# Ordering of the TensorE accumulation banks against the VectorE row sums in a hand-synchronised recurrent convolution kernel with fused group norm

A Trainium2 kernel in raw Bass, reviewed for correctness before it was run.

## The reference

~~~python
import numpy as np
import jax
import jax.numpy as jnp
def _softmax(x, axis=-1):
    return jax.nn.softmax(x, axis=axis)
def _gelu(x):
    return jax.nn.gelu(x, approximate=True)
def _silu(x):
    return jax.nn.silu(x)
def _sigmoid(x):
    return jax.nn.sigmoid(x)
def _layernorm(x, axis=-1, eps=1e-05):
    m = jnp.mean(x, axis=axis, keepdims=True)
    v = jnp.var(x, axis=axis, keepdims=True)
    return (x - m) / jnp.sqrt(v + eps)
def _scatter_add(tgt, idx, src, axis=0):
    return tgt.at[idx].add(src)
def _segment_sum(src, seg, n):
    return jax.ops.segment_sum(src, seg, n)
kernel_name = 'mk_conv_preact_d1_conv_nchw2048_r2_a66e94'
def setup_inputs(seed: int=0):
    np.random.seed(seed)
    _w = jnp.asarray
    def _rec_inputs():
        import jax
        import jax.numpy as jnp
        _gk = jax.random.key(seed)
        x = -9.26e-05 + 0.9999 * jax.random.normal(jax.random.fold_in(_gk, 1), (4, 1024, 48, 48), jnp.float32)
        return x
    x = _rec_inputs()
    def _L0_conv_setup():
        import jax, jax.numpy as jnp
        import numpy as np
        N, C, H, WD = (4, 1024, 48, 48)
        KH = 9
        key = jax.random.key(seed)
        k1, k2, k3 = jax.random.split(key, 3)
        fea = jax.random.normal(k1, (N, C, H, WD), dtype=jnp.float32)
        W = jax.random.normal(k2, (C, C, KH, 1), dtype=jnp.float32) * 0.01
        b = jax.random.normal(k3, (C,), dtype=jnp.float32) * 0.01
        return {'fea': fea, 'W': W, 'b': b}
    _L0_conv_all = _L0_conv_setup()
    _L0_conv_in = {k: v for k, v in _L0_conv_all.items() if k in ('W', 'b')}
    del _L0_conv_all
    return {'x': x, 'L0_conv_W': _L0_conv_in['W'], 'L0_conv_b': _L0_conv_in['b']}
def reference(x, L0_conv_W, L0_conv_b):
    import jax
    import jax.numpy as jnp
    def _L0_conv_ref(fea, W, b):
        import jax, jax.numpy as jnp
        import numpy as np
        N, C, H, WD = (4, 1024, 48, 48)
        KH = 9
        kh = W.shape[2]
        Wm = W[:, :, (kh - 1) // 2, 0]
        bb = b[None, :, None]
        def step(carry, x):
            new = jax.nn.relu(jnp.einsum('oc,ncw->now', Wm, carry) + bb) + x
            return (new, new)
        xs = jnp.moveaxis(fea, 2, 0)
        _, ys = jax.lax.scan(step, xs[0], xs[1:])
        down = jnp.concatenate([xs[:1], ys], axis=0)
        _, ys2 = jax.lax.scan(step, down[-1], down[:-1], reverse=True)
        stack = jnp.concatenate([ys2, down[-1:]], axis=0)
        return jnp.moveaxis(stack, 0, 2)
    def _gn(v, G=32, eps=1e-05):
        B_, C_, H_, W_ = v.shape
        g = v.reshape(B_, G, C_ // G, H_, W_)
        m = jnp.mean(g, axis=(2, 3, 4), keepdims=True)
        s = jnp.var(g, axis=(2, 3, 4), keepdims=True)
        return ((g - m) / jnp.sqrt(s + eps)).reshape(v.shape)
    def _ln_c(v, eps=1e-06):
        m = jnp.mean(v, axis=1, keepdims=True)
        s = jnp.var(v, axis=1, keepdims=True)
        return (v - m) / jnp.sqrt(s + eps)
    def _ln_t(v, eps=1e-05):
        m = jnp.mean(v, axis=-1, keepdims=True)
        s = jnp.var(v, axis=-1, keepdims=True)
        return (v - m) / jnp.sqrt(s + eps)
    def _to_tokens(v):
        B_, C_, H_, W_ = v.shape
        return v.reshape(B_, C_, H_ * W_).transpose(0, 2, 1)
    def _from_tokens(t, like):
        B_, C_, H_, W_ = like.shape
        return t.transpose(0, 2, 1).reshape(B_, C_, H_, W_)
    x = x + _L0_conv_ref(_gn(x), L0_conv_W, L0_conv_b)
    return x
_drawn_inputs = setup_inputs
def setup_inputs(seed=0):
    import zlib
    import numpy as np
    out = dict(_drawn_inputs(seed))
    spreads = {}
    factors = {'L0_conv_b': 8.0}
    for name, (base, spread) in spreads.items():
        noise = np.random.default_rng([zlib.crc32(name.encode()), seed]).standard_normal(out[name].shape)
        drawn = base * np.exp(spread * noise) if base else spread * noise
        out[name] = jnp.asarray(drawn.astype(out[name].dtype))
    for name, factor in factors.items():
        out[name] = (out[name] * factor).astype(out[name].dtype)
    return out
~~~

## The kernel before

This version failed with a data race:

~~~text
PsumBankConflict: PSUM bank conflict (core 0): PE WRITE(bank1) and the earlier DVE READ(bank1) both use PSUM bank 1, partitions 0-31, and nothing orders them: the earlier instruction is DVE instruction #262 and engine PE is only synchronized with DVE instructions through #261. Two engines may not access one 2048-byte PSUM bank within the same 32-partition quadrant at the same time, reads included and whether or not their bytes overlap (here partitions 0-127 on DVE and 0-127 on PE): the bank is one single-ported RAM per partition and the hardware does not arbitrate. On trn2 the NEFF runs to completion and NRT reports TRAINIUM_NC_ERROR_TYPE_PSUM_COLLISION (NRT_EXEC_COMPLETED_WITH_ERR, code 1004), a colliding read can return corrupted data and a colliding Activation or DVE write is mostly dropped; measured for every pairing of a PE write, an Activation read or write and a DVE read or write in one block, clean across quadrants and across banks. Order the two with a semaphore wait, or put them on different banks. (neuron-cc's scheduler fences such pairs, in a pass concourse does not run; Tile serializes the accesses to each PSUM bank.)
Prior Instruction I-3272 : DVE TensorTensor out=[dt.float32@area1_set+8960:[[12288, 128], [1, 256]]] in=[dt.float32@bank1_set+256:[[512, 128], [1, 256]], dt.float32@bias_sb_set+768:[[1024, 128], [1, 256]]] op=AluOpType.add  update:S[sum_ready]++1
[cut]
~~~

~~~python
from contextlib import ExitStack
import numpy as np
import concourse.bass as bass
from concourse import mybir
from concourse.alu_op_type import AluOpType as ALU
F32 = mybir.dt.float32
F32R = mybir.dt.float32r
ACT = mybir.ActivationFunctionType
P = 128
K = 8
C = 1024
H = 48
NI = 4
CHUNKS = 3
Q = 64
HALF = 512
PIECE = 256
PIECES = 4
GN_GROUP = 32
NG = C // GN_GROUP
GN_EPS = 1e-5
BN_DIM = 6
TILE_PAIRS = 12
TILES = 6
COL_CHUNKS = 4
LAST_CHUNKS = 8
A_SLOTS = 6
A_OWN = 4
Y_SLOTS = 4
T_BANKS = 6
X_SLOTS = 4
ROWS = H - 1
STEPS = CHUNKS * ROWS * 2
G = STEPS // 2
V_POOL = 5
MEMBERS = ((0, 1), (2, 0), (1, 2))
TAKEN = (0, 2, 1)
HOMES = ((3, 1), (2, 0), (1, 2))
SLOTS = 4
UNITS = ((0, 0), (1, 0), (2, 0), (3, 0), (0, 1), (1, 1), (4, 0), (5, 0), (6, 0), (7, 0),
         (2, 1), (3, 1), (4, 1), (5, 1), (6, 1), (7, 1))
TURN_AFTER = {2: (1, 2), 4: (1, 3), 12: (0, 0), 14: (0, 1)}
def steps_of(g):
    lower, upper = MEMBERS[g % 3]
    t = {(2 * g) % 3: 2 * g, (2 * g + 1) % 3: 2 * g + 1}
    return ((lower, t[lower] // 3), (upper, t[upper] // 3))
def is_up(step):
    return step >= ROWS
def row_of(step):
    return 2 * ROWS - 1 - step if is_up(step) else step + 1
def maker(chunk, row):
    if row == 0:
        return (0, chunk) if chunk < 2 else (1, 1)
    g = (3 * (row - 1) + chunk) // 2
    return g + 2, MEMBERS[g % 3].index(chunk)
def build(nc, x_seq, w_t, bias, down_seq, out_seq):
    with ExitStack() as ctx:
        def sb(name, shape, dt=F32):
            return ctx.enter_context(nc.sbuf_tensor(name, shape, dt))
        def sem(name):
            return ctx.enter_context(nc.semaphore(name))
        w_hi = sb("w_hi", [P, K, C], F32R)
        w_lo = sb("w_lo", [P, K, C], F32R)
        st_hi = sb("st_hi", [P, K, SLOTS, Q], F32R)
        st_lo = sb("st_lo", [P, K, SLOTS, Q], F32R)
        area = [sb(f"area{a}", [P, TILE_PAIRS * C]) for a in range(2)]
        a_ring = sb("a_ring", [P, A_OWN * C])
        bias_sb = sb("bias_sb", [P, C])
        bn = sb("bn", [P, NG, TILES * BN_DIM])
        ident = sb("ident", [P, P])
        group_avg = sb("group_avg", [P, P])
        ones = sb("ones", [P, P])
        block_a = sb("block_a", [P, Q])
        block_b = sb("block_b", [P, Q])
        moments = sb("moments", [P, NG, 2])
        delta = sb("delta", [P, NG])
        spread = sb("spread", [P, NG])
        gn_mean = sb("gn_mean", [P, NG])
        gn_var = sb("gn_var", [P, NG])
        gn_root = sb("gn_root", [P, NG])
        gn_std = sb("gn_std", [P, NG])
        gn_rstd = sb("gn_rstd", [P, NG])
        eps = sb("eps", [P, 1])
        table_probe = sb("table_probe", [P, 1])
        bank = [ctx.enter_context(nc.psum_tensor(f"bank{b}", [P, HALF], F32)) for b in range(8)]
        stat_tile = [a[:, :].rearrange("p (j e) -> p j e", j=TILE_PAIRS) for a in area]
        w_raw = [area[0][:, k * C:(k + 1) * C] for k in range(K)]
        def late(i):
            return area[1][:, i * C:(i + 1) * C]
        y_tile = [late(i) for i in range(Y_SLOTS)]
        x_tile = [late(Y_SLOTS + i) for i in range(X_SLOTS)]
        summed = late(Y_SLOTS + X_SLOTS)
        a_tile = [a_ring[:, i * C:(i + 1) * C] for i in range(A_OWN)]
        a_tile += [late(Y_SLOTS + X_SLOTS + 1 + i) for i in range(A_SLOTS - A_OWN)]
        first_x = late(Y_SLOTS + X_SLOTS + 1 + A_SLOTS - A_OWN)
        def acc(half):
            return bank[half]
        def turned(yt, m):
            return bank[2 + (PIECES * yt + m // 2) % T_BANKS][:, (m % 2) * P:(m % 2 + 1) * P]
        def turned_piece(yt, j, lo, hi):
            b = bank[2 + (PIECES * yt + j) % T_BANKS]
            return b[:, 0:PIECE].rearrange("p (m s c) -> p m s c", m=2, s=2)[:, :, lo:hi, :]
        def cols(j):
            return slice(j * PIECE, (j + 1) * PIECE)
        def home(st, yt, j):
            if yt < 2:
                return st[:, 2 * j:2 * j + 2, (0, 2)[yt]:(2, 3)[yt], :]
            lower, upper = HOMES[(yt - 2) % 3]
            if lower < upper:
                return st[:, 2 * j:2 * j + 2, lower:upper + 1, :]
            return st[:, 2 * j:2 * j + 2, lower:(upper - 1 if upper else None):upper - lower, :]
        def halves(yt):
            return (1, 2) if yt == 1 else (0, 2)
        def stationary(st, g, k):
            first = TAKEN[g % 3]
            return st[:, k, first:first + 2, :].rearrange("p s c -> p (s c)")
        def per_group(tile):
            return tile.rearrange("p (i e) -> p i e", e=GN_GROUP)
        def table(t):
            return t[:, :].unsqueeze(2).broadcast_to([P, NG, GN_GROUP])
        stat_loaded = [[sem(f"stat_loaded{a}_{c}") for c in range(COL_CHUNKS)] for a in range(2)]
        last_loaded = [sem(f"last_loaded{c}") for c in range(LAST_CHUNKS)]
        first_loaded = [sem(f"first_loaded{i}") for i in range(2)]
        bias_loaded = sem("bias_loaded")
        w_loaded = [sem(f"w_loaded{k}") for k in range(K)]
        a_loaded = [sem(f"a_loaded{i}") for i in range(A_SLOTS)]
        x_loaded = [sem(f"x_loaded{i}") for i in range(X_SLOTS)]
        d_stored = [sem(f"d_stored{i}") for i in range(Y_SLOTS)]
        out_stored = [sem(f"out_stored{i}") for i in range(X_SLOTS)]
        w_hi_ready = sem("w_hi_ready")
        w_lo_ready = sem("w_lo_ready")
        w_lo_rest_ready = sem("w_lo_rest_ready")
        stats_done = sem("stats_done")
        const_ready = sem("const_ready")
        mask_step = sem("mask_step")
        mask_ready = sem("mask_ready")
        bn_step = sem("bn_step")
        moments_ready = sem("moments_ready")
        mean_summed = sem("mean_summed")
        spread_ready = sem("spread_ready")
        var_summed = sem("var_summed")
        std_ready = sem("std_ready")
        gn_ready = sem("gn_ready")
        p1_centred = sem("p1_centred")
        p1_ready = sem("p1_ready")
        first_centred = sem("first_centred")
        centred = sem("centred")
        xn_ready = sem("xn_ready")
        acc_ready = sem("acc_ready")
        sum_ready = sem("sum_ready")
        y_ready = sem("y_ready")
        t_ready = sem("t_ready")
        hi_ready = sem("hi_ready")
        lo_ready = sem("lo_ready")
        out_ready = sem("out_ready")
        def y_count(g, j):
            return PIECES * (g + 1) + j + 1
        def t_count(yt, j):
            return PIECES * yt + j + 1
        downs = [[not is_up(s) for _, s in steps_of(g)] for g in range(G)]
        stored_rows = {0: (0, 1), 1: (1,)}
        for g in range(G):
            stored_rows[g + 2] = tuple(i for i in range(2) if downs[g][i] and row_of(steps_of(g)[i][1]) < H - 1)
        d_count, so_far = {}, [0] * Y_SLOTS
        for yt in range(G + 2):
            so_far[yt % Y_SLOTS] += 16 * len(stored_rows[yt])
            d_count[yt] = so_far[yt % Y_SLOTS]
        made_out = {}
        for g in range(G):
            made_out[g] = tuple(i for i in range(2) if not downs[g][i] or row_of(steps_of(g)[i][1]) == H - 1)
        outs = [g for g in range(G) if made_out[g]]
        norms = [g for g in range(G) if any(downs[g])]
        assert outs[0] == 69 and all(len(made_out[g]) == 2 for g in outs) and norms == list(range(71))
        def load_step(g):
            made = [maker(c, row_of(s))[0] - 2 for c, s in steps_of(g) if is_up(s)]
            return max([g - A_SLOTS] + [m + 1 for m in made])
        def seq(chunk, row):
            return CHUNKS * row + chunk
        def half(tile, i):
            return tile[i * Q:(i + 1) * Q, :]
        block = ctx.enter_context(nc.Block())
        @block.sync
        def _(sp):
            def load_addend(g):
                for i, (c, s) in enumerate(steps_of(g)):
                    if is_up(s):
                        yt = maker(c, row_of(s))[0]
                        sp.wait_ge(d_stored[yt % Y_SLOTS], d_count[yt])
                        rows = down_seq[seq(c, row_of(s)), :, :]
                    else:
                        rows = x_seq[seq(c, row_of(s)), :, :]
                    sp.dma_start(half(a_tile[g % A_SLOTS], i), rows).then_inc(a_loaded[g % A_SLOTS], 16)
            def stat_source(i, lo, hi):
                j0 = 2 * TILE_PAIRS * i
                return x_seq[j0:j0 + 2 * TILE_PAIRS, :, lo:hi].rearrange("(j t) q e -> (t q) j e", t=2)
            for i in range(TILES - 1):
                for c in range(COL_CHUNKS):
                    if i >= 2:
                        sp.wait_ge(stats_done, (i - 2) * COL_CHUNKS + c + 1)
                    lo, hi = c * C // COL_CHUNKS, (c + 1) * C // COL_CHUNKS
                    sp.dma_start(stat_tile[i % 2][:, :, lo:hi], stat_source(i, lo, hi)
                                 ).then_inc(stat_loaded[i % 2][c], 16)
            for g in range(A_OWN):
                load_addend(g)
            for c in range(LAST_CHUNKS):
                if c % 2 == 0:
                    sp.wait_ge(stats_done, (TILES - 3) * COL_CHUNKS + c // 2 + 1)
                lo, hi = c * C // LAST_CHUNKS, (c + 1) * C // LAST_CHUNKS
                sp.dma_start(stat_tile[1][:, :, lo:hi], stat_source(TILES - 1, lo, hi)).then_inc(last_loaded[c], 16)
            sp.wait_ge(stats_done, (TILES - 1) * COL_CHUNKS)
            for k in range(K):
                sp.dma_start(w_raw[k], w_t[k]).then_inc(w_loaded[k], 16)
            sp.wait_ge(stats_done, (TILES - 1) * COL_CHUNKS + LAST_CHUNKS)
            for i, (yt, c) in enumerate(((0, 0), (0, 1), (1, 0), (1, 2))):
                dst = y_tile[0] if yt == 0 else first_x
                sp.dma_start(half(dst, i % 2), x_seq[c, :, :]).then_inc(first_loaded[yt], 16)
            for g in range(A_OWN, A_SLOTS):
                load_addend(g)
            sp.wait_ge(y_ready, PIECES)
            for i, c in enumerate((0, 1)):
                sp.dma_start(down_seq[c, :, :], half(y_tile[0], i)).then_inc(d_stored[0], 16)
            sp.wait_ge(p1_ready, 1)
            sp.dma_start(down_seq[2, :, :], half(y_tile[1], 1)).then_inc(d_stored[1], 16)
            def store_out(g):
                sp.wait_ge(out_ready, outs.index(g) + 1)
                for i, (c, s) in enumerate(steps_of(g)):
                    sp.dma_start(out_seq[seq(c, row_of(s)), :, :], half(x_tile[g % X_SLOTS], i)
                                 ).then_inc(out_stored[g % X_SLOTS], 16)
            for g in range(G):
                sp.wait_ge(y_ready, y_count(g, PIECES - 1))
                for i in stored_rows[g + 2]:
                    c, s = steps_of(g)[i]
                    yt = g + 2
                    sp.dma_start(down_seq[seq(c, row_of(s)), :, :], half(y_tile[yt % Y_SLOTS], i)
                                 ).then_inc(d_stored[yt % Y_SLOTS], 16)
                for to in range(g, min(G, g + A_SLOTS + 1)):
                    if to >= A_SLOTS and load_step(to) == g:
                        load_addend(to)
                if g - 1 in outs:
                    store_out(g - 1)
                to = g + 2
                if to in outs:
                    before = outs.index(to) // X_SLOTS
                    if before:
                        sp.wait_ge(out_stored[to % X_SLOTS], 32 * before)
                    for i, (c, s) in enumerate(steps_of(to)):
                        sp.dma_start(half(x_tile[to % X_SLOTS], i), x_seq[seq(c, row_of(s)), :, :]
                                     ).then_inc(x_loaded[to % X_SLOTS], 16)
            store_out(G - 1)
            for i in range(X_SLOTS):
                sp.wait_ge(out_stored[i], 32 * len([g for g in outs if g % X_SLOTS == i]))
        @block.gpsimd
        def _(pool):
            pool.memset(ones[:, :], 1.0).then_inc(mask_step, 1)
            pool.memset(block_a[:, :], 1.0 / GN_GROUP).then_inc(mask_step, 1)
            pool.memset(block_b[:, :], 1.0 / GN_GROUP).then_inc(mask_step, 1)
            pool.wait_ge(mask_step, 3)
            pool.affine_select(out=ident[:, :], in_=ones[:, :], pattern=[[-1, P]], compare_op=ALU.is_equal,
                               fill=0.0, base=0, channel_multiplier=1).then_inc(mask_ready, 1)
            def of_images(tile, pattern, base, mult):
                v = tile[:, :].rearrange("p (n w) -> p n w", n=NI)
                return pool.affine_select(out=v, in_=v, pattern=pattern, compare_op=ALU.is_ge, fill=0.0,
                                          base=base, channel_multiplier=mult)
            w = Q // NI
            of_images(block_a, [[-w, NI], [0, w]], 0, 1).then_inc(mask_step, 1)
            of_images(block_b, [[-w, NI], [0, w]], -Q, 1).then_inc(mask_step, 1)
            pool.wait_ge(mask_step, 5)
            of_images(block_a, [[w, NI], [0, w]], w - 1, -1).then_inc(mask_step, 1)
            of_images(block_b, [[w, NI], [0, w]], Q + w - 1, -1).then_inc(mask_step, 1)
            pool.wait_ge(mask_step, 7)
            for i in range(2):
                pool.tensor_tensor(group_avg[:, i * Q:(i + 1) * Q], block_a[:, :], block_b[:, :],
                                   ALU.add).then_inc(mask_ready, 1)
            for k in range(V_POOL):
                pool.wait_ge(w_hi_ready, k + 1)
                pool.tensor_tensor(w_lo[:, k, :], w_raw[k], w_hi[:, k, :].bitcast(F32),
                                   ALU.subtract).then_inc(w_lo_ready, 1)
            pool.wait_ge(gn_ready, 1)
            def normalise(g):
                pool.wait_ge(a_loaded[g % A_SLOTS], 32 * (g // A_SLOTS + 1))
                parts = Q * sum(downs[g])
                assert downs[g][0]
                t = per_group(a_tile[g % A_SLOTS])[0:parts]
                pool.tensor_tensor(t, t, table(gn_mean)[0:parts], ALU.subtract).then_inc(centred, 1)
                pool.wait_ge(centred, g + 1)
                pool.tensor_tensor(t, t, table(gn_rstd)[0:parts], ALU.mult).then_inc(xn_ready, 1)
            def first_tile():
                pool.wait_ge(first_loaded[1], 32)
                pool.tensor_tensor(per_group(y_tile[1]), per_group(first_x), table(gn_mean),
                                   ALU.subtract).then_inc(p1_centred, 1)
                pool.wait_ge(p1_centred, 1)
                pool.tensor_tensor(per_group(y_tile[1]), per_group(y_tile[1]), table(gn_rstd),
                                   ALU.mult).then_inc(p1_ready, 1)
            def output(g):
                n = outs.index(g)
                pool.wait_ge(x_loaded[g % X_SLOTS], 32 * (n // X_SLOTS + 1))
                pool.wait_ge(y_ready, y_count(g, PIECES - 1))
                t = x_tile[g % X_SLOTS]
                pool.tensor_tensor(t, t, y_tile[(g + 2) % Y_SLOTS], ALU.add).then_inc(out_ready, 1)
            first_tile()
            for g in norms:
                normalise(g)
            for g in outs:
                output(g)
        @block.scalar
        def _(act):
            act.dma_start(bias_sb[:, :], bias[0:1, :].broadcast_to([P, C])).then_inc(bias_loaded, 16)
            act.wait_ge(const_ready, 1)
            act.activation(table_probe[:, :], eps[:, 0:1], ACT.Sqrt)
            for k in range(2):
                act.wait_ge(w_loaded[k], 16)
                act.activation(w_hi[:, k, :], w_raw[k], ACT.Copy).then_inc(w_hi_ready, 1)
            act.wait_ge(var_summed, 1)
            act.activation(gn_std[:, :], bank[7][:, 0:NG], ACT.Sqrt, bias=eps[:, 0:1]).then_inc(std_ready, 1)
            for k in range(2, K):
                act.wait_ge(w_loaded[k], 16)
                act.activation(w_hi[:, k, :], w_raw[k], ACT.Copy).then_inc(w_hi_ready, 1)
            def split_hi(yt, j):
                act.wait_ge(t_ready, t_count(yt, j))
                act.activation(home(st_hi, yt, j), turned_piece(yt, j, *halves(yt)), ACT.Copy).then_inc(hi_ready, 1)
            for yt in range(G + 1):
                for j in range(PIECES):
                    split_hi(yt, j)
        @block.vector
        def _(dve):
            dve.memset(eps[:, :], GN_EPS).then_inc(const_ready, 1)
            def group_stats(i, lo, hi):
                for n in range(lo, hi):
                    final = dve.bn_stats(bn[:, n, i * BN_DIM:(i + 1) * BN_DIM],
                                         stat_tile[i % 2][:, :, n * GN_GROUP:(n + 1) * GN_GROUP])
                return final
            for i in range(TILES - 1):
                for c in range(COL_CHUNKS):
                    dve.wait_ge(stat_loaded[i % 2][c], 16 * (i // 2 + 1))
                    group_stats(i, c * NG // COL_CHUNKS, (c + 1) * NG // COL_CHUNKS).then_inc(stats_done, 1)
            def group_moments(c):
                dve.wait_ge(stats_done, (TILES - 1) * COL_CHUNKS + c + 1)
                for n in range(c * NG // LAST_CHUNKS, (c + 1) * NG // LAST_CHUNKS):
                    final = dve.bn_aggr(moments[:, n, :], bn[:, n, :])
                final.then_inc(moments_ready, 1)
            for c in range(LAST_CHUNKS):
                dve.wait_ge(last_loaded[c], 16)
                group_stats(TILES - 1, c * NG // LAST_CHUNKS, (c + 1) * NG // LAST_CHUNKS).then_inc(stats_done, 1)
                if c >= 1:
                    group_moments(c - 1)
            group_moments(LAST_CHUNKS - 1)
            dve.wait_ge(mean_summed, 1)
            dve.wait_ge(moments_ready, LAST_CHUNKS)
            dve.tensor_tensor(delta[:, :], moments[:, :, 0], bank[6][:, 0:NG], ALU.subtract).then_inc(bn_step, 1)
            dve.wait_ge(bn_step, 1)
            dve.tensor_tensor(spread[:, :], delta[:, :], delta[:, :], ALU.mult).then_inc(bn_step, 1)
            dve.wait_ge(bn_step, 2)
            dve.tensor_tensor(spread[:, :], spread[:, :], moments[:, :, 1], ALU.add).then_inc(spread_ready, 1)
            dve.tensor_copy(gn_mean[:, :], bank[6][:, 0:NG]).then_inc(bn_step, 1)
            dve.wait_ge(var_summed, 1)
            dve.wait_ge(std_ready, 1)
            dve.reciprocal(gn_root[:, :], gn_std[:, :]).then_inc(bn_step, 1)
            dve.tensor_scalar(gn_var[:, :], bank[7][:, 0:NG], GN_EPS, None, ALU.add).then_inc(bn_step, 1)
            dve.wait_ge(bn_step, 4)
            dve.tensor_tensor(spread[:, :], gn_root[:, :], gn_root[:, :], ALU.mult).then_inc(bn_step, 1)
            dve.wait_ge(bn_step, 6)
            dve.scalar_tensor_tensor(out=delta[:, :], in0=spread[:, :], scalar=-0.5, in1=gn_var[:, :],
                                     op0=ALU.mult, op1=ALU.mult).then_inc(bn_step, 1)
            dve.wait_ge(bn_step, 7)
            dve.scalar_tensor_tensor(out=gn_rstd[:, :], in0=delta[:, :], scalar=1.5, in1=gn_root[:, :],
                                     op0=ALU.add, op1=ALU.mult).then_inc(gn_ready, 1)
            def split_lo(yt, j):
                dve.wait_ge(hi_ready, t_count(yt, j))
                dve.tensor_tensor(home(st_lo, yt, j), turned_piece(yt, j, *halves(yt)),
                                  home(st_hi, yt, j).bitcast(F32), ALU.subtract).then_inc(lo_ready, 1)
            dve.wait_ge(gn_ready, 1)
            dve.wait_ge(first_loaded[0], 32)
            per = PIECE // GN_GROUP
            for j in range(PIECES):
                t = per_group(y_tile[0])[:, j * per:(j + 1) * per]
                dve.tensor_tensor(t, t, table(gn_mean)[:, j * per:(j + 1) * per], ALU.subtract
                                  ).then_inc(first_centred, 1)
                dve.wait_ge(first_centred, j + 1)
                dve.tensor_tensor(t, t, table(gn_rstd)[:, j * per:(j + 1) * per], ALU.mult).then_inc(y_ready, 1)
            for j in range(PIECES):
                split_lo(0, j)
            for k in range(V_POOL, K):
                dve.wait_ge(w_hi_ready, k + 1)
                dve.tensor_tensor(w_lo[:, k, :], w_raw[k], w_hi[:, k, :].bitcast(F32),
                                  ALU.subtract).then_inc(w_lo_rest_ready, 1)
            for j in range(PIECES):
                split_lo(1, j)
            dve.wait_ge(bias_loaded, 16)
            def add_row(g, j):
                yt = g + 2
                dve.tensor_tensor(summed[:, cols(j)], acc(j // 2)[:, (j % 2) * PIECE:(j % 2 + 1) * PIECE],
                                  bias_sb[:, cols(j)], ALU.add).then_inc(sum_ready, 1)
                if j == 0:
                    if any(downs[g]):
                        dve.wait_ge(xn_ready, g + 1)
                    if not all(downs[g]):
                        dve.wait_ge(a_loaded[g % A_SLOTS], 32 * (g // A_SLOTS + 1))
                    if yt >= Y_SLOTS:
                        dve.wait_ge(d_stored[yt % Y_SLOTS], d_count[yt - Y_SLOTS])
                    if g - Y_SLOTS in outs:
                        dve.wait_ge(out_ready, outs.index(g - Y_SLOTS) + 1)
                dve.wait_ge(sum_ready, PIECES * g + j + 1)
                dve.scalar_tensor_tensor(out=y_tile[yt % Y_SLOTS][:, cols(j)], in0=summed[:, cols(j)], scalar=0.0,
                                         in1=a_tile[g % A_SLOTS][:, cols(j)], op0=ALU.max, op1=ALU.add
                                         ).then_inc(y_ready, 1)
            for g in range(G):
                for o in range(2):
                    dve.wait_ge(acc_ready, 2 * g + o + 1)
                    for j in (2 * o, 2 * o + 1):
                        add_row(g, j)
                    if g < G - 1:
                        for j in (2 * o, 2 * o + 1):
                            split_lo(g + 2, j)
        @block.tensor
        def _(pe):
            pe.wait_ge(mask_ready, 3)
            pe.wait_ge(moments_ready, LAST_CHUNKS)
            pe.matmul(bank[6][:, 0:NG], group_avg[:, :], moments[:, :, 0], start=True, stop=True
                      ).then_inc(mean_summed, 1)
            pe.wait_ge(spread_ready, 1)
            pe.matmul(bank[7][:, 0:NG], group_avg[:, :], spread[:, :], start=True, stop=True
                      ).then_inc(var_summed, 1)
            def turn(yt, j):
                for m in (2 * j, 2 * j + 1):
                    final = pe.transpose(turned(yt, m), y_tile[yt % Y_SLOTS][:, m * P:(m + 1) * P], ident[:, :])
                final.then_inc(t_ready, 1)
            def unit(g, k, o):
                final = k == K - 1
                if (k, o) in ((k, 0),):
                    pe.wait_ge(hi_ready, t_count(g + 1 if g else 0, k // 2))
                if g == 0 and o == 0:
                    pe.wait_ge(w_hi_ready, k + 1)
                out, span = acc(o)[:, :], slice(o * HALF, (o + 1) * HALF)
                pe.matmul(out, stationary(st_hi, g, k), w_hi[:, k, span], start=(k == 0), stop=False)
                if g == 0 and o == 0:
                    if k < V_POOL:
                        pe.wait_ge(w_lo_ready, k + 1)
                    else:
                        pe.wait_ge(w_lo_rest_ready, k - V_POOL + 1)
                pe.matmul(out, stationary(st_hi, g, k), w_lo[:, k, span], start=False, stop=False)
                if o == 0:
                    pe.wait_ge(lo_ready, t_count(g + 1 if g else 0, k // 2))
                last = pe.matmul(out, stationary(st_lo, g, k), w_hi[:, k, span], start=False, stop=final)
                if final:
                    last.then_inc(acc_ready, 1)
            for j in range(PIECES):
                pe.wait_ge(y_ready, j + 1)
                turn(0, j)
            for g in range(G):
                for n, (k, o) in enumerate(UNITS):
                    unit(g, k, o)
                    if g == 0 and n in (6, 8):
                        pe.wait_ge(p1_ready, 1)
                        for j in ((0, 1), (2, 3))[n == 8]:
                            turn(1, j)
                    if n in TURN_AFTER:
                        before, j = TURN_AFTER[n]
                        of = g - before
                        if 0 <= of < G - 1:
                            pe.wait_ge(y_ready, y_count(of, j))
                            turn(of + 2, j)
def kernel(x, L0_conv_W, L0_conv_b):
    import concourse.bacc as bacc
    from concourse.bass_utils import run_bass_kernel_spmd
    x, w, b = np.asarray(x), np.asarray(L0_conv_W), np.asarray(L0_conv_b)
    N, C_, H_, W = x.shape
    tap = (w.shape[2] - 1) // 2
    w16 = W // CHUNKS
    x_seq = np.ascontiguousarray(x.reshape(N, C_, H_, CHUNKS, w16).transpose(2, 3, 0, 4, 1)).reshape(H_ * CHUNKS, Q, C_)
    w_t = np.ascontiguousarray(w[:, :, tap, 0].T).reshape(K, P, C_)
    bias = np.ascontiguousarray(b.reshape(1, C_))
    nc = bacc.Bacc("TRN2", target_bir_lowering=False, num_devices=1)
    arrays = {"x_seq": x_seq, "w_t": w_t, "bias": bias}
    ins = [nc.dram_tensor(name, a.shape, F32, kind="ExternalInput").ap() for name, a in arrays.items()]
    down_seq = nc.dram_tensor("down_seq", x_seq.shape, F32, kind="Internal").ap()
    out_seq = nc.dram_tensor("out_seq", x_seq.shape, F32, kind="ExternalOutput").ap()
    build(nc, *ins, down_seq, out_seq)
    got = run_bass_kernel_spmd(nc, [arrays], core_ids=[0]).results[0]["out_seq"]
    return np.ascontiguousarray(got.reshape(H_, CHUNKS, N, w16, C_).transpose(2, 4, 0, 1, 3)).reshape(N, C_, H_, W)
~~~

## The change

The kernel runs a down-and-up row recurrence over three width chunks, two chunk-steps per TensorE pass. It uses split hi/lo float32r matmuls, accumulates into PSUM banks 0 and 1, and rotates transposes through banks 2 to 7. The change makes TensorE wait, before it opens each bank's accumulation for a new step, until VectorE has read the previous step's sums out of that bank. It reuses the existing `sum_ready` count for this, and simplifies the condition guarding the `hi_ready` wait.

~~~diff
--- before.py
+++ after.py
@@ -425,9 +425,11 @@
                     final = pe.transpose(turned(yt, m), y_tile[yt % Y_SLOTS][:, m * P:(m + 1) * P], ident[:, :])
                 final.then_inc(t_ready, 1)
             def unit(g, k, o):
                 final = k == K - 1
-                if (k, o) in ((k, 0),):
+                if k == 0 and g >= 1:
+                    pe.wait_ge(sum_ready, PIECES * (g - 1) + 2 * o + 2)
+                if o == 0:
                     pe.wait_ge(hi_ready, t_count(g + 1 if g else 0, k // 2))
                 if g == 0 and o == 0:
                     pe.wait_ge(w_hi_ready, k + 1)
                 out, span = acc(o)[:, :], slice(o * HALF, (o + 1) * HALF)
~~~

## The check

The check is the build for the chip, then a run in the instruction-level simulator with its race detector on. The run must end, and the outputs must be finite and agree with the reference within bounds. The ways it can end:

A. it passes
B. a data race: two accesses to the same memory (SBUF, PSUM or DRAM) that nothing orders, a PSUM bank conflict among them
C. a semaphore race: a wait that different increments can meet, or an increment or clear that is not ordered with a wait and can change what the wait sees
D. deadlock or hang: instructions wait on each other for ever, whether the build finds the cycle, the simulator stops, or the run times out
E. NaN or inf turns up in an output or on the way
F. wrong values: finite, but they differ from the reference by more than the check allows
G. a read of memory that was never written or still holds another tile's data, or an access out of bounds
H. the build refuses the kernel: no space, an operand or instruction that the hardware rules do not allow, or a check of the builder such as low-precision accumulation
I. the chip stops the program with an error

## The review, before the run

**The changed wait.** `acc(o)` is bank 0 or 1. PE writes it, and only DVE reads it, in `add_row`, which increments `sum_ready` once per piece in the order j = 0..3. After step g-1 the count for j=1 is 4(g-1)+2, and for j=3 it is 4(g-1)+4. The new wait `PIECES * (g - 1) + 2 * o + 2` gives exactly these two values. It stands before the only `start=True` matmul of each bank and step.

The reported conflict was at g=1, unit (0,1). There PE knew only y piece 2 of step 0 (`TURN_AFTER[2]`), not the read of piece 3. The new value at that point is 4, which covers the read. Step 0 has no earlier sum to wait for.

**Deadlock.** Unit (0,1) of step g needs sum piece 3 of g-1.
- DVE reaches it after `acc_ready` 2g, which comes from the last unit of g-1.
- Before that, DVE needs `split_lo(g+1, 0..1)`, whose transposes PE issued in g-1 at n=12 and n=14.
- `split_lo(g+1, 2..3)` needs PE turns in step g, but it follows both add_rows, so there is no cycle.

**Transpose banks.** Piece 4yt+j uses bank 2+(4yt+j)%6 and is overwritten six pieces later.
- `turn(g+1,2)` at n=2 replaces piece (g,0). PE has already waited for `lo_ready` of (g+1,0).
- `turn(g+2,0)` at n=12 replaces (g,2). For g >= 1 PE has waited for `lo_ready` of (g+1,3) by n=9; at g=0 it has waited for that of (0,3).
- ACT and DVE never read one bank together: `split_lo` waits on `hi_ready`, and the next ACT read waits on a later `t_ready`.
- Banks 6 and 7 from the statistics are released through `gn_ready` and then `p1_ready`.

**Stationary slots.** Step g reads slots (0,1), (2,3), (1,2) by g%3, and its output goes to (3,1), (2,0), (1,2). The upper half's target slot is never one that g+1 reads. Pieces 0 and 1 are turned at n=12 and n=14, after the last reads of k=0..1 (n=5) and k=2..3 (n=11). Safe.

**y_tile, four slots.** DVE waits for `d_stored` at `d_count[yt - Y_SLOTS]` and, in the output phase, for `out_ready` of g-4. PE's old transposes precede the `acc_ready` that DVE waits for. Safe.

**a_tile, six slots.** A reload comes no earlier than `y_ready` of g-6. Around the turn, `load_step` gives 68 for step 70, 69 for 71 and 67 for 72; all precede their consumer and lie inside the `g + A_SLOTS + 1` scan. Step 70 is half down and half up: it waits for both `xn_ready` 71 and `a_loaded` 384. Safe.

**x_tile.** The load for step `to` waits for 32·before on `out_stored`. The store of to-4 was issued one SP iteration earlier, so SP does not block itself.

**summed.** RAW is covered by the `sum_ready` self-wait. For WAR, PE takes `y_ready` of all four pieces by n=4, before `acc_ready` for the next step at n=9.

**DRAM down_seq.** The up-sweep loads wait for the storing tile's `d_count`. The next store on that semaphore cannot be issued before that count was seen, so increments do not mix.

**Semaphores.** `sum_ready` has one in-order incrementing engine, so a second waiting engine adds no ambiguity.

**Layout and numerics.** The `maker`, `seq` and output transposes agree with the reference; row 47 is output from the down sweep. The hi/lo products keep three terms, and rstd gets a Newton step. Every stationary slot is written before its first read. The build and step 0 were already accepted in the earlier version, and no operand shape changes.

The place that deserves the least trust is the part after step 1, which the earlier run never reached, above all steps 67 to 73, where SP reorders loads and Pool moves from normalising to output. The numbers there close.

Chances: A 0.87, B 0.05, C 0.01, D 0.02, E 0.01, F 0.02, G 0.01, H 0.005, I 0.005.

Forecast: A

## The result

The version passed the check. It also gave the right result on a Trainium2 chip.

## Why

**What the earlier version lacked.** The tool named DVE instruction #262, a read of `bank1` from column 256, with PE synchronised only through #261. Counting DVE's compute instructions from 1, without waits:

- One `memset`, 192 `bn_stats` and 32 `bn_aggr` reach 225, and nine group-norm instructions reach 234.
- Eight for the first tile reach 242. Four `split_lo`, three `w_lo` and four more `split_lo` reach 253.
- In trip g=0, pieces 0 and 1 take 254 to 257, two `split_lo` take 258 and 259, and piece 2 takes 260 and 261.

So #262 is the sum of piece 3 at g=0. This fits the printed operands, since `bias_sb_set+768` is `cols(3)`. #261 is the `y_ready` increment of piece 2. PE waits for that increment after unit n=2 of g=1, through `TURN_AFTER[2]`. Unit n=4 is `(0, 1)` and opens bank 1 again. The wait for piece 3 came only after that unit, through `TURN_AFTER[4]`.

**What orders it now.** `pe.wait_ge(sum_ready, PIECES * (g - 1) + 2 * o + 2)` stands before the `start=True` matmul. For o=1 the value is 4(g-1)+4, the increment carried by the read of piece 3 itself. DVE alone raises `sum_ready`, once per piece in program order, so the count names that read. At g=1 the value is 4, which covers #262.

For o=0 the code shows an older order as well. In trip g-1, PE waits at n=14 for `y_count(g - 1, 1)`, which follows both reads of bank 0. By the code that half of the wait is redundant. A version with only the o=1 half was not run.

**Why it does not hang.** In PE's program order the `acc_ready` increments of trip g-1 come first, at n=9 and n=15, and the wait for bank 1 comes later, at n=4 of trip g. Between them DVE needs `split_lo(g+1, 0)` and `split_lo(g+1, 1)`, whose transposes PE issued at n=12 and n=14 of trip g-1. `split_lo(g+1, 2)` and `split_lo(g+1, 3)` come after both row sums in DVE's order, so the awaited read does not depend on them.

**Slips that would break it (not run).**

- `2 * o + 1` would release bank 1 at count 4(g-1)+3, when only piece 2 had been read. Piece 3 would race as before.
- `PIECES * g` in place of `PIECES * (g - 1)` would make PE wait for a sum that DVE can form only after PE's own later `acc_ready` increment. That is a deadlock.

**The other edit.** `(k, o) in ((k, 0),)` is true exactly when o is 0, so `if o == 0:` changes nothing.

**The other tight places.** Transposes rotate through six banks. The piece turned at n=2 of trip g replaces (g,0), and PE has by then waited for `lo_ready` of (g+1,0), which DVE raises later than that of (g,0). Banks 6 and 7 come free through `gn_ready` and then `p1_ready`. Around the turn of the sweep, step 70 is half down and half up. `load_step(70)` is 68, because its up row was made at step 67, and `d_stored` guards the read back from `down_seq`.

**What is not settled.** The earlier run is shown only to have failed with this conflict, so of the two runs only the passing one vouches for later trips. No single other wait was removed, so the runs do not show which of the remaining waits are needed.

## On a chip

A simulator pass leaves open the chip's own timing and the rounding of its float32r products and Sqrt table; the right result on the chip answers this for that one run. The ScalarE skill page gives Sqrt a loose error budget, and the code refines the reciprocal root with one Newton step; how closely the simulator models float32r rests on nothing shown.

## The review in hindsight

The forecast was right. The deciding step was "There PE knew only y piece 2 of step 0 (`TURN_AFTER[2]`), not the read of piece 3. The new value at that point is 4". It tied the tool's message to one place in PE's order and checked the new count against that place. The second deciding step was the deadlock argument, which separated the transposes DVE needs before the awaited read from those it needs only after it.

One small gap: the review treats both banks alike. It does not say that bank 0 was already ordered by the `y_ready` wait at n=14 of the previous trip, which explains why the detector named bank 1. The forecast did not depend on this.

## What to carry to other kernels

When a PSUM bank is opened again for a new accumulation, find the last read of that bank by each other engine and check that the writer waits, directly or through another engine, for an increment on that read, or on a later compute instruction or drain of the same engine. A wait on an earlier piece alone, even of the same bank, leaves the last read unordered. When a wait is added to repair a race, work out its value for each bank and place the awaited increment in both engines' code order, to see that it does not depend on anything behind the wait. The PSUM skill page's rule is to guard by bank and quadrant, not by address, and it warns that an increment on a trailing nop is not a completion signal.
